# Modulated normalization, gated linear scan mixing and block-quantized gated feed-forward layer

A Trainium2 kernel in Tile, and a series of changes to it. Each change is traced through the code, then its result is given.

The first phase walks 64 slots (16 token blocks of 512 tokens, four feature groups each) and three closing ones: `mix` runs split F16 matmuls on `T` into PSUM banks, then `gates`, `scan`, `read_out` and `residual` finish the group one or more slots later. `start` prepares slot 0: it loads the projection weights into `scratch`, scales each column of groups 0 and 1 by its inverse norm through `square_qkva`, `sum_qkva`, `inverse_qkva` and `spread_qkva`, and splits the result into high and low F16 halves in `wqT`; slots 1 and 2 finish this for groups 2 and 3. The later slots also block-quantize the feed-forward weights, which take over the slots of `scratch`. The second phase runs the quantized feed-forward on 64 token tiles and adds the result to `out`. `tc.manual_schedule` keeps the printed order on all five engines, and the dependency tracking of tiles supplies the waits between engines and the release of slots.

## The inputs

The reference program's inputs, by name, type and shape:

~~~text
L0_attn_x: float32 [2, 4096, 512]
L0_attn_W_qkva: float32 [1536, 512]
L0_attn_gamma: float32 [512]
L0_ffn_w_gate: float32 [1408, 512]
L0_ffn_w_up: float32 [1408, 512]
L0_ffn_w_down: float32 [512, 1408]
L0_c: float32 [2, 512]
L0_wmod: float32 [512, 3072]
~~~

## The kernel

This version passes the check below.

~~~python
from contextlib import ExitStack
import concourse.bass as bass
import concourse.tile as tile
from concourse import mybir
from concourse._compat import with_exitstack
from concourse.masks import make_identity
F32 = mybir.dt.float32
F16 = mybir.dt.float16
BF16 = mybir.dt.bfloat16
U16 = mybir.dt.uint16
AF = mybir.ActivationFunctionType
ALU = mybir.AluOpType
AX = mybir.AxisListType
PSUM = bass.MemoryType.PSUM
DRAM = bass.MemoryType.DRAM
P = 128
D = 512
KC = D // P
B = 2
N = 4096
INTER = 1408
IC = INTER // P
QB = 16
NBX = D // QB
NBH = INTER // QB
TB = 512
BPB = N // TB
NBLK = B * BPB
NT = B * N // P
CHUNKS = [(0, 512), (512, 1024), (1024, 1408)]
WIDE = [(j, n1 - n0) for j, (n0, n1) in enumerate(CHUNKS)]
TIE = 1.0 + 3.0 * 2.0**-23
UNTIE = 1.0 - 3.0 * 2.0**-23
MAGIC = 2.0**22
FLOOR = 1.25 * MAGIC
WPEAK = 2.0**11
XGAIN = 2.0**8
@with_exitstack
def tile_adaln_block(
    ctx: ExitStack,
    tc: tile.TileContext,
    x: bass.AP,
    w_qkva: bass.AP,
    gamma: bass.AP,
    w_gate: bass.AP,
    w_up: bass.AP,
    w_down: bass.AP,
    c: bass.AP,
    wmod: bass.AP,
    out: bass.AP,
):
    nc = tc.nc
    V, A, G, T, S = nc.vector, nc.scalar, nc.gpsimd, nc.tensor, nc.sync
    const = ctx.enter_context(tc.tile_pool(name="const", bufs=1))
    work = ctx.enter_context(tc.tile_pool(name="work", bufs=2))
    small = ctx.enter_context(tc.tile_pool(name="small", bufs=3))
    dram = ctx.enter_context(tc.tile_pool(name="dram", bufs=1, space=DRAM))
    psm = ctx.enter_context(tc.tile_pool(name="psm", bufs=1, space=PSUM))
    pst = ctx.enter_context(tc.tile_pool(name="pst", bufs=2, space=PSUM))
    modd = [dram.tile([B, D], F32, name=f"modd_{s}") for s in range(6)]
    def ctile(shape, dtype, name, tag=None):
        return const.tile(shape, dtype, name=name, tag=tag or name)
    def bank(j, shape=(P, TB)):
        return psm.tile(list(shape), F32, name="mm", tag=f"mm{j}")
    def side(shape):
        return pst.tile(list(shape), F32, name="sd", tag="sd")
    mhalf = ctile([P, 4], F32, "mhalf")
    V.memset(mhalf, -0.5)
    phalf = ctile([P, 4], F32, "phalf")
    V.memset(phalf, 0.5)
    ugu = ctile([P, 2], F32, "ugu")
    ud = ctile([P, 1], F32, "ud")
    def blocks(ap):
        return ap.rearrange("p (b k) -> p b k", k=QB)
    def spread(ap, nb):
        return ap.unsqueeze(2).to_broadcast([P, nb, QB])
    def flat(ap):
        return ap.rearrange("p a d -> p (a d)")
    ring = None
    def quant(src, sb, rt, nb, hl, late=False):
        inv = small.tile([P, nb], F32, name="inv", tag=f"inv{nb}", bufs=2)
        V.reciprocal(inv, sb)
        sh = small.tile([P, nb], BF16, name="sh", tag=f"sh{nb}", bufs=2)
        A.activation(sh, sb, AF.Copy, scale=rt)
        yield
        pool, w = (ring, INTER) if nb == NBH else (work, D)
        xn = pool.tile([P, w], F32, name="xn", tag=f"xn{w}", bufs=1)[:, : nb * QB]
        V.tensor_tensor(blocks(xn), blocks(src), spread(inv, nb), ALU.mult)
        sl = small.tile([P, nb], F32, name="sl", tag=f"sl{nb}", bufs=2)
        V.scalar_tensor_tensor(
            out=sl, in0=sb, scalar=rt, in1=sh, op0=ALU.mult, op1=ALU.subtract
        )
        she = pool.tile([P, w], BF16, name="she", tag=f"she{w}", bufs=1)[:, : nb * QB]
        if not late:
            A.activation(blocks(she), spread(sh, nb), AF.Copy, scale=WPEAK)
        yield
        a = src
        A.activation(a, xn, AF.Abs, scale=MAGIC)
        if late:
            A.activation(blocks(she), spread(sh, nb), AF.Copy, scale=WPEAK)
        sle = pool.tile([P, w], F16, name="sle", tag=f"sle{w}", bufs=1)[:, : nb * QB]
        A.activation(blocks(sle), spread(sl, nb), AF.Copy, scale=WPEAK)
        yield
        V.scalar_tensor_tensor(out=xn, in0=a, scalar=FLOOR, in1=xn, op0=ALU.max, op1=ALU.add)
        yield
        nq = hl[:, 0, :]
        V.scalar_tensor_tensor(out=nq, in0=a, scalar=FLOOR, in1=xn, op0=ALU.max, op1=ALU.subtract)
        yield
        V.tensor_tensor(hl[:, 1, :], nq, sle, ALU.mult)
        yield
        V.tensor_tensor(nq, nq, she, ALU.mult)
    def run(steps):
        for _ in steps:
            pass
    def act_scales(am, nb, gain, ncol, got):
        sb = small.tile([P, nb], F32, name="sb", tag=f"sb{nb}", bufs=2)
        V.tensor_scalar(sb, am, 6e-12, TIE / 6.0, ALU.max, ALU.mult)
        rms = small.tile([P, 1], F32, name="rms", tag=f"rms{nb}")
        V.tensor_reduce(rms, sb, AX.X, ALU.max)
        rt = small.tile([P, 1], F32, name="rt", tag=f"rt{nb}")
        V.reciprocal(rt, rms)
        u = small.tile([P, ncol], F32, name="u", tag=f"u{nb}", bufs=5)
        A.activation(u, gain, AF.Copy, scale=rms)
        got += [sb, rt, u]
    def block_max(am, src):
        V.tensor_reduce(
            am, src.rearrange("p (b k) -> p b k", k=QB), AX.X, ALU.max, apply_absolute_value=True
        )
    def moments(xt):
        st = small.tile([P, 6], F32, name="st", tag="st")
        V.bn_stats(st, xt)
        return st
    def mean_rstd(st):
        mv = small.tile([P, 2], F32, name="mv", tag="mv", bufs=5)
        V.bn_aggr(mv, st)
        rstd = small.tile([P, 1], F32, name="rstd", tag="rstd", bufs=5)
        G.tensor_scalar(rstd, mv[:, 1:2], 1e-5, None, ALU.add)
        G.tensor_tensor(rstd, rstd, mhalf[:, 0:1], ALU.pow)
        return mv[:, 0:1], rstd
    def center(xt, mean, scale):
        h = load_tile()
        V.scalar_tensor_tensor(
            out=h, in0=xt, scalar=mean, in1=scale, op0=ALU.subtract, op1=ALU.mult
        )
        return h
    def shift(h, rstd, by):
        V.scalar_tensor_tensor(out=h, in0=h, scalar=rstd, in1=by, op0=ALU.mult, op1=ALU.add)
    def new_hl():
        return work.tile([P, 2, D], F16, name="hl", tag="hl", bufs=4)
    def load_tile():
        return work.tile([P, D], F32, name="ld", tag="ld", bufs=6)
    pa = ExitStack()
    apool = pa.enter_context(tc.tile_pool(name="apool", bufs=1))
    def atile(shape, dtype, name, bufs=1):
        return apool.tile(shape, dtype, name=name, tag=name, bufs=bufs)
    scratch = [ctile([P, INTER * KC], F32, f"scratch{j}", tag=f"weights{j}") for j in range(3)]
    def piece(j, n, w):
        return scratch[j][:, n * D : (n + w) * D]
    wm = {}
    for s, (j, n) in {1: (0, 0), 0: (0, KC), 2: (1, 0), 3: (1, KC), 4: (0, 0), 5: (0, KC)}.items():
        wm[s] = piece(j, n, KC).rearrange("p (k e) -> p k e", k=KC)
    def group(e):
        j, n = (2, 3 * e) if e < 3 else (1, 2 * KC)
        return piece(j, n, 3).rearrange("p (k f) -> p k f", k=KC)
    wq = [group(e) for e in range(KC)]
    spare = scratch[2].bitcast(BF16)[:, 18 * D : 22 * D]
    wsq = spare[:, : KC * 3 * P].rearrange("p (k f) -> p k f", k=KC)
    diag = spare[:, KC * 3 * P : (KC + 1) * 3 * P].rearrange("p (a f) -> p a f", a=3)
    cT = atile([P, KC, B], F32, "cT")
    sc = atile([P, KC, B], F32, "sc")
    gT = atile([P, KC], F32, "gT")
    ident = atile([P, P], BF16, "ident")
    ones = atile([P, P], BF16, "ones")
    with nc.allow_non_contiguous_dma(reason="c is 4 KB"):
        for b in range(B):
            S.dma_start(cT[:, :, b], c[b].rearrange("(k p) -> p k", p=P))
    warm = atile([P, 4], F32, "warm")
    A.activation(warm, mhalf, AF.Sigmoid)
    A.activation(sc, cT, AF.Sigmoid)
    V.tensor_mul(sc, sc, cT)
    make_identity(nc, ident)
    V.tensor_scalar(ident, ident, 1.0 / XGAIN, None, ALU.mult)
    V.memset(ones, 1.0)
    def load_mod(s, pieces=1):
        w = KC // pieces
        for k in range(0, KC, w):
            S.dma_start(
                wm[s][:, k : k + w, :],
                wmod[k * P : (k + w) * P, s * D : (s + 1) * D].rearrange("(k p) e -> p k e", p=P),
            )
    def mod_spread(s, b):
        pm = side((P, D))
        for k in range(KC):
            T.matmul(
                pm,
                sc[:, k, b : b + 1].to_broadcast([P, P]),
                wm[s][:, k, :],
                start=k == 0,
                stop=k == KC - 1,
            )
        return pm
    def mod_rows(s):
        pm = side((P, D))
        for k in range(KC):
            T.matmul(pm[:B, :], sc[:, k, :], wm[s][:, k, :], start=k == 0, stop=k == KC - 1)
        return s, pm[:B, :]
    def mod_columns(s):
        pm = side((P, KC, B))
        for e in range(KC):
            for k in range(KC):
                T.matmul(
                    pm[:, e, :],
                    wm[s][:, k, e * P : (e + 1) * P],
                    sc[:, k, :],
                    start=k == 0,
                    stop=k == KC - 1,
                )
        return pm
    def signed_floor(dst, src, mag):
        A.activation(mag, src, AF.Abs)
        V.tensor_scalar(dst, src, 0.0, 2.0, ALU.is_ge, ALU.mult)
        V.tensor_scalar(mag, mag, 0.25, None, ALU.max)
        V.scalar_tensor_tensor(
            out=dst, in0=dst, scalar=1.0, in1=mag, op0=ALU.subtract, op1=ALU.mult
        )
    def mod_store(s, pm, tag="row"):
        row = apool.tile([B, D], F32, name="row", tag=tag, bufs=1)
        if s == 5:
            signed_floor(row, pm, apool.tile([B, D], F32, name="mag", tag="y", bufs=3))
        else:
            A.activation(row, pm, AF.Copy, bias=1.0 if s in (1, 4) else 0.0)
        G.dma_start(modd[s], row)
    def mod_load(s, b, tag):
        t = ctile([P, D], F32, f"mod{s}_{b}", tag=tag)
        S.dma_start(t, modd[s][b : b + 1, :].to_broadcast([P, D]))
        return t
    wqT = [atile([P, 2, KC, 3, P], F16, f"wqT{e}") for e in range(KC)]
    us = atile([P, KC, 3], F32, "us")
    rs = atile([P, KC, 3], BF16, "rs")
    gq = atile([P, KC, B], F32, "gq")
    def load_qkva(e):
        for k in range(0, KC, 2):
            S.dma_start(wq[e][:, k : k + 2], w_qkva[e][:, k : k + 2])
    def square_qkva(e, k):
        A.activation(wsq[:, k, :], wq[e][:, k, :], AF.Square, scale=gT[:, k : k + 1])
    def sum_qkva(e, ps):
        for part in range(3):
            for k in range(KC):
                T.matmul(
                    ps[:, part : part + 1],
                    wsq[:, k, part * P : (part + 1) * P],
                    ones[:, :1],
                    start=k == 0,
                    stop=k == KC - 1,
                )
        return ps
    def inverse_qkva(e, ps):
        V.tensor_scalar(
            us[:, e, :], ps, 1e-36, 2.0**-28 / (XGAIN * XGAIN), ALU.max, ALU.mult
        )
        G.tensor_tensor(rs[:, e, :], us[:, e, :], mhalf[:, :3], ALU.pow)
        V.tensor_tensor(
            diag,
            ident.unsqueeze(1).to_broadcast([P, 3, P]),
            rs[:, e, :].unsqueeze(2).to_broadcast([P, 3, P]),
            ALU.mult,
        )
        V.reciprocal(us[:, e, :], rs[:, e, :])
    def spread_qkva(e, ps):
        T.matmul(ps, ones, diag.rearrange("p a f -> p (a f)"), start=True, stop=True)
        return ps
    def scale_qkva(e, k, ps):
        w = wq[e][:, k, :]
        V.scalar_tensor_tensor(
            out=w, in0=w, scalar=gT[:, k : k + 1], in1=ps, op0=ALU.mult, op1=ALU.mult
        )
    def parts_qkva(e, k):
        return (wqT[e][:, n, k : k + 2].rearrange("p k a f -> p k (a f)") for n in range(2))
    def hi_qkva(e, k):
        hi, _ = parts_qkva(e, k)
        A.copy(hi, wq[e][:, k : k + 2, :])
    def lo_qkva(e, k):
        hi, lo = parts_qkva(e, k)
        V.tensor_tensor(lo, wq[e][:, k : k + 2, :], hi, ALU.subtract)
    PARTS = (2, 1, 0)
    xld, xstat, xh, xrows = {}, {}, {}, {}
    def norm_load(g):
        i, t = divmod(g, KC)
        if i not in xrows:
            xrows[i] = apool.tile([P, KC, D], F32, name="xr", tag="xr", bufs=4)
        xld[g] = xrows[i][:, t, :]
        b, t0 = divmod(g * P, N)
        S.dma_start(xld[g], x[b, t0 : t0 + P, :])
    def norm_moments(g):
        xstat[g] = moments(xld[g])
    def norm_stats(g):
        xstat[g] = mean_rstd(xstat[g])
    def norm_center(g):
        xh[g] = center(xld.pop(g), xstat[g][0], ca[g * P // N])
    def norm_shift(g, by=None):
        shift(xh[g], xstat.pop(g)[1], sa[g * P // N] if by is None else by)
    def norm_square(g):
        h = xh[g]
        sq = work.tile([P, D], BF16, name="sq", tag="sq", bufs=1)
        ss = small.tile([P, 1], F32, name="ss", tag="ss")
        A.activation(sq, h, AF.Square, accum_out=ss)
        xh[g] = h, ss
    def norm_gain(g, engine=V):
        h, ss = xh[g]
        engine.tensor_scalar(ss, ss, 1e-24, 1.0 / (D * XGAIN * XGAIN), ALU.max, ALU.mult)
        rn = small.tile([P, 1], F32, name="rn", tag="rn")
        G.tensor_tensor(rn, ss, mhalf[:, 0:1], ALU.pow)
        xh[g] = h, rn
    def norm_hi(g):
        h, rn = xh[g]
        hl = new_hl()
        A.activation(hl[:, 0, :], h, AF.Copy, scale=rn)
        xh[g] = h, rn, hl
    def norm_lo(g, xT):
        h, rn, hl = xh.pop(g)
        V.scalar_tensor_tensor(
            out=hl[:, 1, :], in0=h, scalar=rn, in1=hl[:, 0, :], op0=ALU.mult, op1=ALU.subtract
        )
        t = g % KC
        S.dma_start_transpose(xT[:, :, t * P : (t + 1) * P], flat(hl))
    def new_xT():
        return apool.tile([P, 2 * KC, TB], F16, name="xT", tag="xT", bufs=2)
    carry = [None] * KC
    PASSES = [(0, 0), (0, 1), (1, 0)]
    def mix(i, xT, e, got):
        ps = [bank(3 * (e % 2) + j) for j in range(3)]
        got.append((i, e, ps))
        width = P if i == 0 and e == 0 else TB
        for t in range(0, TB, width):
            for pp, part in zip(ps, PARTS):
                n = 0
                for k in range(KC):
                    for wp, xp in PASSES:
                        T.matmul(
                            pp[:, t : t + width],
                            wqT[e][:, wp, k, part, :],
                            xT[:, xp * KC + k, t : t + width],
                            start=n == 0,
                            stop=n == 3 * KC - 1,
                        )
                        n += 1
                yield
    def gates(i, e, ps):
        sig = apool.tile([P, TB], F32, name="sig", tag="sig", bufs=1)
        A.activation(sig, ps[0], AF.Sigmoid, scale=us[:, e, 2:3])
        return i, e, ps, sig
    def scan(i, e, ps, sig):
        y = apool.tile([P, TB], F32, name="y", tag="y", bufs=3)
        init = 0.0 if i % BPB == 0 else carry[e]
        V.tensor_tensor_scan(out=y, data0=sig, data1=ps[1], initial=init, op0=ALU.mult, op1=ALU.add)
        if i % BPB != BPB - 1:
            cy = small.tile([P, 1], F32, name="cy", tag="cy", bufs=8)
            A.copy(cy, y[:, TB - 1 : TB])
            carry[e] = cy
        return i, e, ps, y
    def read_out(i, e, ps, y):
        b = i // BPB
        V.scalar_tensor_tensor(
            out=y, in0=ps[2], scalar=gq[:, e, b : b + 1], in1=y, op0=ALU.mult, op1=ALU.mult
        )
        return i, e, y
    def halves(i, e, y):
        yh = apool.tile([P, 2, TB], U16, name="yh", tag="yh", bufs=1)
        A.copy(yh, y.bitcast(U16).rearrange("p (t h) -> p h t", h=2))
        yt = apool.tile([P, 2, KC, P], U16, name="yt", tag="yt", bufs=2)
        S.dma_start_transpose(
            yt.rearrange("p h t e -> p (h t) e"), yh.rearrange("p h t -> p (h t)")
        )
        return i, e, y, yt
    def joined(i, e, y, yt):
        A.copy(
            y.bitcast(U16).rearrange("p (t e h) -> p t e h", t=KC, h=2),
            yt.rearrange("p h t e -> p t e h"),
        )
        return i, e, y
    def residual(i, e, y):
        xs = xrows[i][:, :, e * P : (e + 1) * P]
        G.tensor_tensor(xs, xs, y.rearrange("p (t e) -> p t e", t=KC), ALU.add)
        b, t0 = divmod(i * TB, N)
        G.dma_start(
            out[b, t0 : t0 + TB, e * P : (e + 1) * P].rearrange("(t p) d -> p t d", p=P), xs
        )
    am_g = [atile([P, NBX], F32, f"amg_{i}") for i in range(IC)]
    am_u = [atile([P, NBX], F32, f"amu_{i}") for i in range(IC)]
    am_d = [[atile([P, w // QB], F32, f"amd_{i}_{j}") for j, w in WIDE] for i in range(KC)]
    gsum = atile([P, 3], F32, "gsum")
    rwk = atile([P, 3], F32, "rwk")
    def load_rows(w, i):
        wt = load_tile()
        S.dma_start(wt, w[i * P : (i + 1) * P, :])
        return wt
    def load_down(i, j):
        n0, n1 = CHUNKS[j]
        wt = load_tile()[:, : n1 - n0]
        S.dma_start(wt, w_down[i * P : (i + 1) * P, n0:n1])
        return wt
    def weight_max(wt, am, col, first):
        block_max(am, wt)
        V.tensor_scalar(am, am, 6e-12, TIE / 6.0, ALU.max, ALU.mult)
        if first:
            V.tensor_reduce(gsum[:, col : col + 1], am, AX.X, ALU.max)
        else:
            m = small.tile([P, 1], F32, name="gm", tag="gm")
            V.tensor_reduce(m, am, AX.X, ALU.max)
            V.tensor_tensor(gsum[:, col : col + 1], gsum[:, col : col + 1], m, ALU.max)
    gmax = dram.tile([P, 3], F32, name="gmax")
    peaks = []
    def collect_max():
        G.dma_start(gmax, gsum)
    def spread_max():
        gall = apool.tile([P, P, 3], F32, name="gall", tag="row", bufs=1)
        G.dma_start(gall, gmax.unsqueeze(0).to_broadcast([P, P, 3]))
        peaks.append(gall)
    def finish_max():
        gs = small.tile([P, 3], F32, name="gs", tag="gs", bufs=1)
        V.tensor_reduce(gs, peaks.pop().rearrange("p q c -> p c q"), AX.X, ALU.max)
        V.reciprocal(rwk, gs)
        un = UNTIE * UNTIE / (WPEAK * WPEAK)
        V.tensor_scalar(ugu, gs[:, 0:2], un, None, ALU.mult)
        V.tensor_scalar(ud, gs[:, 2:3], un, None, ALU.mult)
    wts = {}
    def weights(name, j, shape):
        if name not in wts:
            wts[name] = ctile(shape, F16, name, tag=f"weights{j}")
        return wts[name]
    def quant_rows(wt, i, am, col):
        dst = weights(("wgT", "wuT")[col], col, [P, 2 * KC, INTER])
        hl = new_hl()
        yield from quant(wt, am, rwk[:, col : col + 1], NBX, hl, late=True)
        S.dma_start_transpose(dst[:, :, i * P : (i + 1) * P], flat(hl))
    def wd_chunk(wp, k):
        j = k * P // 512
        n0, n1 = CHUNKS[j]
        return 2 * (n0 // P) + wp * ((n1 - n0) // P) + k - n0 // P
    def quant_down(wt, i, j):
        n0, n1 = CHUNKS[j]
        w = n1 - n0
        dst = weights("wdT", 2, [P, 2 * IC, D])
        hl = new_hl().rearrange("p a d -> p (a d)")[:, : 2 * w]
        yield from quant(
            wt,
            am_d[i][j],
            rwk[:, 2:3],
            w // QB,
            hl.rearrange("p (a d) -> p a d", a=2),
            late=True,
        )
        c = wd_chunk(0, n0 // P)
        S.dma_start_transpose(dst[:, c : c + 2 * w // P, i * P : (i + 1) * P], hl)
    plan = []
    rows = [(i, col, w, ams) for i in range(IC) for col, w, ams in ((0, w_gate, am_g), (1, w_up, am_u))]
    for n in range(0, len(rows), 2):
        plan.append([("max", r) for r in rows[n : n + 2]])
    downs = [(i, j) for i in range(KC) for j, _ in WIDE]
    for n in range(0, len(downs), 2):
        plan.append([("maxd", r) for r in downs[n : n + 2]])
    plan.append([("collect", None)])
    plan.append([("spread", None)])
    plan.append([("finish", None)])
    for n, r in enumerate(rows):
        plan.append([("rows", r)])
    for r in downs:
        plan.append([("down", r)])
    def load_units(items):
        got = []
        for kind, arg in items:
            if kind in ("max", "rows"):
                got.append((kind, arg, load_rows(arg[2], arg[0])))
            elif kind in ("maxd", "down"):
                got.append((kind, arg, load_down(*arg)))
            else:
                got.append((kind, arg, None))
        return got
    def prep_gain(e):
        for part in (0, 1):
            V.tensor_tensor(
                gq[:, e, :], gq[:, e, :], us[:, e, part : part + 1].to_broadcast([P, B]), ALU.mult
            )
    qx, x1s, xst, gbs = {}, {}, {}, {}
    mods = {}
    def mods_for(b):
        if b not in mods:
            mods[b] = (mod_load(4, b, f"mod_c{b}"), mod_load(3, b, f"mod_s{b}"))
        return mods[b]
    def load_x1(i):
        x1 = load_tile()
        b, t0 = divmod(i * P, N)
        S.dma_start(x1, out[b, t0 : t0 + P, :])
        return x1
    def stats_x(x1):
        sq = work.tile([P, D], BF16, name="sq", tag="sq", bufs=1)
        nm = small.tile([P, 1], F32, name="nm", tag="nm", bufs=5)
        A.activation(sq, x1, AF.Copy, scale=-1.0 / D, accum_out=nm)
        sq = work.tile([P, D], BF16, name="sq", tag="sq", bufs=1)
        ss = small.tile([P, 1], F32, name="vs", tag="vs")
        A.activation(sq, x1, AF.Square, bias=nm, accum_out=ss)
        rstd = small.tile([P, 1], F32, name="rstd", tag="rstd", bufs=5)
        G.tensor_scalar(rstd, ss, 1.0 / D, 1e-5, ALU.mult, ALU.add)
        G.tensor_tensor(rstd, rstd, mhalf[:, 0:1], ALU.pow)
        return nm, rstd
    def quant_x(i, x1, st):
        scale, by = mods_for(i * P // N)
        nm, rstd = st
        h = x1
        V.scalar_tensor_tensor(out=h, in0=h, scalar=nm, in1=scale, op0=ALU.add, op1=ALU.mult)
        yield
        shift(h, rstd, by)
        yield
        am = small.tile([P, NBX], F32, name="amx", tag="amx")
        block_max(am, h)
        yield
        got = []
        act_scales(am, NBX, ugu, 2, got)
        sb, rt, u = got
        hl = new_hl()
        yield from quant(h, sb, rt, NBX, hl)
        x2T = work.tile([P, 2 * KC, P], F16, name="x2T", tag="x2T", bufs=3)
        S.dma_start_transpose(x2T, flat(hl))
        qx[i] = x2T, u
    class Unit:
        def __init__(self, kind, arg, wt):
            self.kind, self.arg, self.wt = kind, arg, wt
            self.step = 0
            if kind == "rows":
                i, col, _, ams = arg
                self.gen = quant_rows(wt, i, ams[i], col)
            elif kind == "down":
                self.gen = quant_down(wt, *arg)
        def advance(self, pos):
            if self.kind in ("rows", "down"):
                if pos == self.step:
                    next(self.gen, None)
                    self.step += 1
            elif pos == 3:
                if self.kind == "max":
                    i, col, _, ams = self.arg
                    weight_max(self.wt, ams[i], col, i == 0)
                elif self.kind == "maxd":
                    i, j = self.arg
                    weight_max(self.wt, am_d[i][j], 2, self.arg == (0, 0))
                elif self.kind == "collect":
                    collect_max()
                elif self.kind == "spread":
                    spread_max()
                else:
                    finish_max()
                self.step = 7
    ca = [ctile([P, D], F32, "ca0", tag="mod_c0"), None]
    sa = [ctile([P, D], F32, "sa0", tag="mod_s0"), None]
    def start(first):
        def load_mod_piece(s, k):
            S.dma_start(wm[s][:, k, :], wmod[k * P : (k + 1) * P, s * D : (s + 1) * D])
        S.dma_start(gT, gamma.rearrange("(k p) -> p k", p=P))
        load_qkva(0)
        norm_load(0)
        load_mod(1, KC)
        load_mod(0, KC)
        norm_load(1)
        norm_load(2)
        norm_load(3)
        load_qkva(1)
        for k in range(KC):
            square_qkva(0, k)
        w0 = sum_qkva(0, bank(3)[:, :3])
        pc = mod_spread(1, 0)
        inverse_qkva(0, w0)
        b0 = spread_qkva(0, bank(4)[:, : 3 * P])
        ps = mod_spread(0, 0)
        r1 = mod_rows(1)
        r0 = mod_rows(0)
        norm_moments(0)
        norm_stats(0)
        A.activation(ca[0], pc, AF.Copy, bias=1.0)
        for k in range(0, KC, 2):
            scale_qkva(0, k, b0)
            scale_qkva(0, k + 1, b0)
            hi_qkva(0, k)
        norm_center(0)
        for k in range(0, KC, 2):
            lo_qkva(0, k)
        norm_shift(0, ps)
        A.copy(sa[0], ps)
        norm_square(0)
        norm_gain(0, G)
        norm_moments(1)
        norm_stats(1)
        norm_center(1)
        norm_hi(0)
        norm_shift(1)
        norm_square(1)
        norm_gain(1, G)
        norm_lo(0, xT)
        load_qkva(2)
        step(first, 3)
        norm_moments(2)
        norm_stats(2)
        norm_hi(1)
        for k in range(KC):
            square_qkva(1, k)
        norm_center(2)
        norm_lo(1, xT)
        w1 = sum_qkva(1, bank(5)[:, :3])
        step(first, 3)
        norm_shift(2)
        norm_square(2)
        norm_gain(2, G)
        load_mod_piece(2, 0)
        load_mod_piece(2, 1)
        norm_moments(3)
        norm_stats(3)
        norm_hi(2)
        norm_center(3)
        norm_lo(2, xT)
        load_mod_piece(2, 2)
        load_mod_piece(2, 3)
        norm_shift(3)
        norm_square(3)
        norm_gain(3, G)
        inverse_qkva(1, w1)
        b1 = spread_qkva(1, bank(3)[:, : 3 * P])
        step(first, 3)
        mod_store(*r1, tag="yh")
        norm_hi(3)
        mod_store(*r0)
        scale_qkva(1, 0, b1)
        scale_qkva(1, 1, b1)
        hi_qkva(1, 0)
        norm_lo(3, xT)
        norm_load(KC)
        load_qkva(3)
        norm_load(KC + 1)
        norm_load(KC + 2)
        step(first, 3)
        scale_qkva(1, 2, b1)
        scale_qkva(1, 3, b1)
        hi_qkva(1, 2)
        for k in range(KC):
            square_qkva(2, k)
        w2 = sum_qkva(2, side((P, 3)))
        for k in range(0, KC, 2):
            lo_qkva(1, k)
        norm_moments(KC)
        norm_stats(KC)
        norm_center(KC)
        inverse_qkva(2, w2)
        norm_shift(KC)
        norm_square(KC)
        norm_gain(KC, G)
        norm_moments(KC + 1)
        norm_stats(KC + 1)
    def step(gen, n=1):
        for _ in range(n):
            if gen is not None:
                next(gen, None)
    units, coming = [], []
    gate = rows = None
    joining = []
    NS = NBLK * KC
    MODS = {8: 3, 11: 4, 14: 5}
    plan = [[]] * (KC + 1) + plan
    order = tc.manual_schedule(engines={V.engine, A.engine, G.engine, S.engine, T.engine})
    with order:
        xT = new_xT()
        for slot in range(NS + 3):
            i, e = divmod(slot, KC)
            if e == 0 and slot < NS:
                if slot:
                    xT = nxT
                nxT = new_xT() if i + 1 < NBLK else None
            units, coming = coming, load_units(plan[slot]) if slot < len(plan) else []
            g = slot + KC
            if g + 3 < NT:
                norm_load(g + 3)
            got = []
            turns = mix(i, xT, e, got) if slot < NS else None
            if slot == 0:
                start(turns)
            elif slot == 1:
                spread_ps = spread_qkva(2, side((P, 3 * P)))
                step(turns, 2)
            else:
                step(turns, 3)
            cur = got[0] if slot < NS else None
            late = rows
            rows = None
            if slot == 0:
                cols = mod_columns(2)
            elif slot in MODS:
                rows = mod_rows(MODS[slot])
            if gate is not None:
                gate = gates(*gate)
            if len(joining) == 2 or slot >= NS + 2:
                residual(*joined(*joining.pop(0)))
            if g < NT:
                norm_hi(g)
            if slot == 1:
                for k in range(KC):
                    square_qkva(3, k)
                sum_ps = sum_qkva(3, side((P, 3)))
                step(turns)
            if slot in (1, 2):
                for k in range(0, KC, 2):
                    scale_qkva(slot + 1, k, spread_ps)
                    scale_qkva(slot + 1, k + 1, spread_ps)
                    hi_qkva(slot + 1, k)
            if gate is not None:
                gate = scan(*gate)
            if slot == 1:
                signed_floor(gq, cols, atile([P, KC, B], F32, "mag"))
                prep_gain(0)
            if g + 2 < NT:
                norm_moments(g + 2)
            if gate is not None:
                gate = read_out(*gate)
            if slot in (1, 2):
                for k in range(0, KC, 2):
                    lo_qkva(slot + 1, k)
            if slot == 1:
                inverse_qkva(3, sum_ps)
                spread_ps = spread_qkva(3, side((P, 3 * P)))
            if g < NT:
                norm_lo(g, nxT)
            if gate is not None:
                joining.append(halves(*gate))
            if g + 2 < NT:
                norm_stats(g + 2)
            for u in units:
                u.advance(1)
            if g + 1 < NT:
                norm_center(g + 1)
            for u in units:
                u.advance(2)
                u.advance(3)
            if g + 1 < NT:
                norm_shift(g + 1)
                norm_square(g + 1)
            for u in units:
                u.advance(4)
            coming = [Unit(*c_) for c_ in coming]
            for u in coming:
                u.advance(0)
            if g + 1 < NT:
                norm_gain(g + 1, G)
            for u in units:
                u.advance(5)
                u.advance(6)
            assert all(u.step == 7 for u in units)
            if 0 < slot < KC:
                prep_gain(slot)
            if slot + 2 in MODS:
                load_mod(MODS[slot + 2])
            if late is not None:
                mod_store(*late)
            if slot == KC + 1:
                ca[1] = mod_load(1, 1, "mod_c1")
                sa[1] = mod_load(0, 1, "mod_s1")
            if slot == NS // 2 + KC:
                mods_for(0)
            if slot == NS // 2 + KC + 2:
                gbs[0] = mod_load(5, 0, "mod_gb")
            if slot in (NS - 6, NS - 5):
                for n in range(2):
                    n += 2 * (slot - NS + 6)
                    x1s[n] = load_x1(n)
            if NS - 5 <= slot < NS - 1:
                n = slot - NS + 5
                xst[n] = stats_x(x1s[n])
                if n in (1, 2):
                    run(quant_x(n - 1, x1s.pop(n - 1), xst.pop(n - 1)))
            gate = cur
    tc.no_sync_barrier()
    wgT, wuT, wdT = wts["wgT"], wts["wuT"], wts["wdT"]
    pa.close()
    ring = ctx.enter_context(tc.tile_pool(name="ring", bufs=2))
    def products(i):
        x2T, u = qx.pop(i)
        pairs = []
        for j, (n0, n1) in enumerate(CHUNKS):
            pair = []
            for m, wt in enumerate((wgT, wuT)):
                pp = bank(2 * j + m)
                n = 0
                for k in range(KC):
                    for xp, wp in PASSES:
                        T.matmul(
                            pp[:, : n1 - n0],
                            x2T[:, xp * KC + k, :],
                            wt[:, wp * KC + k, n0:n1],
                            start=n == 0,
                            stop=n == 3 * KC - 1,
                        )
                        n += 1
                pair.append(pp)
            pairs.append(pair)
        return pairs, u, ring.tile([P, INTER], F32, name="hid", tag="hid", bufs=2)
    def silu(j, pairs, u, hid):
        w = CHUNKS[j][1] - CHUNKS[j][0]
        sl = ring.tile([P, 512], F32, name="silu", tag="silu")
        A.activation(sl[:, :w], pairs[j][0][:, :w], AF.Silu, scale=u[:, 0:1])
        return sl
    def gated(j, sl, pairs, u, hid):
        n0, n1 = CHUNKS[j]
        V.scalar_tensor_tensor(
            out=hid[:, n0:n1],
            in0=pairs[j][1][:, : n1 - n0],
            scalar=u[:, 1:2],
            in1=sl[:, : n1 - n0],
            op0=ALU.mult,
            op1=ALU.mult,
        )
    def quant_h(i, hid):
        am = small.tile([P, NBH], F32, name="amh", tag="amh")
        block_max(am, hid)
        got = []
        act_scales(am, NBH, ud, 1, got)
        sb, rt, u = got
        hl = ring.tile([P, 2, INTER], F16, name="hhl", tag="hhl", bufs=2)
        yield from quant(hid, sb, rt, NBH, hl)
        hT = ring.tile([P, 2 * IC, P], F16, name="hT", tag="hT", bufs=3)
        S.dma_start_transpose(hT, flat(hl))
        qh[i] = hT, u
    def down(i):
        hT, u = qh.pop(i)
        pd = side((P, D))
        n = 0
        for k in range(IC):
            for hp, wp in PASSES:
                T.matmul(
                    pd,
                    hT[:, hp * IC + k, :],
                    wdT[:, wd_chunk(wp, k), :],
                    start=n == 0,
                    stop=n == 3 * IC - 1,
                )
                n += 1
        return i, pd, u
    def finish(i, pd, u):
        b, t0 = divmod(i * P, N)
        if b not in gbs:
            t = ring.tile([P, D], F32, name="mod_gb1", tag="mod_gb1", bufs=1)
            S.dma_start(t, modd[5][b : b + 1, :].to_broadcast([P, D]))
            gbs[b] = t
        o = ring.tile([P, D], F32, name="o", tag="o", bufs=3)
        def scaled(d):
            V.scalar_tensor_tensor(
                out=o[:, d], in0=pd[:, d], scalar=u, in1=gbs[b][:, d], op0=ALU.mult, op1=ALU.mult
            )
        if i < NT - 1:
            scaled(slice(0, D))
            G.dma_start(out[b, t0 : t0 + P, :], o, accum_op=ALU.add)
            return
        for d0 in range(0, D, D // 2):
            d = slice(d0, d0 + D // 2)
            scaled(d)
            V.tensor_tensor(o[:, d], o[:, d], last_x1[:, d], ALU.add)
            S.dma_start(out[b, t0 : t0 + P, d], o[:, d])
    LAG, LEAD = 2, 2
    qh = {}
    with tc.manual_schedule(engines={V.engine, A.engine, G.engine, S.engine, T.engine}):
        h = None
        ended = []
        for i in range(NT):
            last = i == NT - 1
            work_i = products(i)
            downs = [] if i == NT - 2 else [i - LAG - 1, i - LAG] if last else [i - LAG]
            ending, ended = ended, [down(d) for d in downs if d >= 0]
            x = None
            if i + LEAD < NT:
                x = quant_x(i + LEAD, x1s.pop(i + LEAD), xst.pop(i + LEAD))
            if i + LEAD + 2 < NT:
                x1s[i + LEAD + 2] = load_x1(i + LEAD + 2)
            step(x, 2)
            step(h)
            step(h)
            step(h, 2)
            sl = silu(0, *work_i)
            step(x)
            if i + LEAD + 1 < NT and i > 0:
                xst[i + LEAD + 1] = stats_x(x1s[i + LEAD + 1])
            step(x)
            gated(0, sl, *work_i)
            step(x)
            sl = silu(1, *work_i)
            step(x)
            for e in ending:
                finish(*e)
            step(x, 4)
            gated(1, sl, *work_i)
            gated(2, silu(2, *work_i), *work_i)
            h = quant_h(i, work_i[2])
            step(h, 3)
        step(h, 2)
        last_x1 = load_x1(NT - 1)
        finish(*ended.pop(0))
        step(h, 3)
        ended.append(down(NT - 2))
        finish(*ended.pop(0))
        ended.append(down(NT - 1))
        for e in ended:
            finish(*e)
_TC = dict(schedule_with_timeline_sim=True)
_INS = [
    "L0_attn_x",
    "L0_attn_W_qkva",
    "L0_attn_gamma",
    "L0_ffn_w_gate",
    "L0_ffn_w_up",
    "L0_ffn_w_down",
    "L0_c",
    "L0_wmod",
]
_OUTS = [((B, N, D), "float32")]
def kernel(**inputs):
    import numpy as _np
    import concourse.bacc as _bacc
    import concourse.tile as _tile
    from concourse import mybir as _mybir
    from concourse.bass_utils import run_bass_kernel_spmd as _run
    nc = _bacc.Bacc("TRN2", target_bir_lowering=False, num_devices=1)
    arrays, args = {}, []
    for name in _INS:
        a = _np.asarray(inputs[name])
        if name == "L0_attn_W_qkva":
            a = a.reshape(3, KC, P, KC, P).transpose(1, 4, 3, 0, 2).reshape(KC, P, KC, 3 * P)
        a = _np.ascontiguousarray(a)
        arrays[f"in_{name}_dram"] = a
        args.append(
            nc.dram_tensor(
                f"in_{name}_dram", a.shape, _mybir.dt.from_np(a.dtype), kind="ExternalInput"
            ).ap()
        )
    for i, (shape, dtype) in enumerate(_OUTS):
        dt = _mybir.dt.from_np(_np.dtype(dtype))
        args.append(nc.dram_tensor(f"out_{i}_dram", shape, dt, kind="ExternalOutput").ap())
    with _tile.TileContext(nc, **_TC) as tc:
        tile_adaln_block(tc, *args)
    r = _run(nc, [arrays], core_ids=[0])
    got = tuple(r.results[0][f"out_{i}_dram"] for i in range(len(_OUTS)))
    return got[0]
~~~

## The check

Each version is built for the chip and then run in the instruction-level simulator with its race detector on. The run must end, and the outputs must be finite and agree with the reference within bounds. A version can fail by a data race (a PSUM bank conflict among them), a semaphore race, a deadlock, NaN or inf, wrong values, a read of memory that it has not written, or a refusal by the build. The simulator fills memory that was never written with NaN and refuses most reads of bytes that still belong to an earlier tile. Tile gives a tile its slot at its first write; tiles of one tag take their slots in the order in which the code first writes them, while other ready work may be reordered; a deadlock over slots is found when the kernel is built.

## Change 1, to the kernel above

~~~diff
--- before.py
+++ after.py
@@ -627,9 +627,10 @@
         mod_store(*r1, tag="yh")
         norm_hi(3)
         mod_store(*r0)
-        scale_qkva(1, 0, b1)
-        scale_qkva(1, 1, b1)
-        hi_qkva(1, 0)
+        for k in range(0, KC, 2):
+            scale_qkva(1, k, b1)
+            scale_qkva(1, k + 1, b1)
+            hi_qkva(1, k)
         norm_lo(3, xT)
         norm_load(KC)
         load_qkva(3)
~~~

The change replaces the two scalings and the `hi_qkva(1, 0)` call that follow `mod_store(*r0)` in `start` with a loop that scales and splits all four `k` of `wq[1]` there. Two things are to be checked: whether each `wq[1][:, k, :]` is multiplied by `gT` and `b1` exactly once over the whole of `start`, and whether `b1` keeps its slot of `bank(3)` until its last reader.

`inverse_qkva` turns a column's sum of squares S into a factor: `2.0**-28 / (XGAIN * XGAIN)`, the power of -0.5 and the `1.0 / XGAIN` in `ident` make `b1` equal to 2^14/√S, up to BF16 rounding. One `scale_qkva` therefore leaves every entry at or below about 16384, with a root mean square of 16384/√512 = 724 over the 512 rows. The new loop does this for k = 0 to 3. Behind the next `step(first, 3)` the lines `scale_qkva(1, 2, b1)`, `scale_qkva(1, 3, b1)` and `hi_qkva(1, 2)` still stand, and `scale_qkva` works in place (`out=w, in0=w`). So k = 2 and 3 are multiplied twice.

With an even gamma the second factor is 724/rms(w), and the root mean square becomes 2^19/rms(w). That exceeds the F16 limit of 65504 for any weights with rms below 8. The second `hi_qkva(1, 2)` casts these values and stores infinities in `wqT[1]`.

`b1` itself stays valid. Slot 0's `mix` uses banks 0 to 2, and the next `mm3` tile is first written in slot 1, after the last scaling.

Verdict: it produces NaN or inf.

Result: the version produced NaN or inf.

~~~text
NonfiniteError: wqT1_108 has 97285 nonfinite elements, 98.96341959635416%
~~~

## Change 2, to the kernel above

~~~diff
--- before.py
+++ after.py
@@ -171,6 +171,9 @@
     gT = atile([P, KC], F32, "gT")
     ident = atile([P, P], BF16, "ident")
     ones = atile([P, P], BF16, "ones")
+    make_identity(nc, ident)
+    V.tensor_scalar(ident, ident, 1.0 / XGAIN, None, ALU.mult)
+    V.memset(ones, 1.0)
     with nc.allow_non_contiguous_dma(reason="c is 4 KB"):
         for b in range(B):
             S.dma_start(cT[:, :, b], c[b].rearrange("(k p) -> p k", p=P))
@@ -178,9 +181,6 @@
     A.activation(warm, mhalf, AF.Sigmoid)
     A.activation(sc, cT, AF.Sigmoid)
     V.tensor_mul(sc, sc, cT)
-    make_identity(nc, ident)
-    V.tensor_scalar(ident, ident, 1.0 / XGAIN, None, ALU.mult)
-    V.memset(ones, 1.0)
     def load_mod(s, pieces=1):
         w = KC // pieces
         for k in range(0, KC, w):
@@ -594,11 +594,11 @@
         norm_shift(1)
         norm_square(1)
         norm_gain(1, G)
+        norm_moments(2)
+        norm_stats(2)
         norm_lo(0, xT)
         load_qkva(2)
         step(first, 3)
-        norm_moments(2)
-        norm_stats(2)
         norm_hi(1)
         for k in range(KC):
             square_qkva(1, k)
@@ -615,6 +615,8 @@
         norm_stats(3)
         norm_hi(2)
         norm_center(3)
+        inverse_qkva(1, w1)
+        b1 = spread_qkva(1, bank(3)[:, : 3 * P])
         norm_lo(2, xT)
         load_mod_piece(2, 2)
         load_mod_piece(2, 3)
@@ -627,18 +629,16 @@
         mod_store(*r1, tag="yh")
         norm_hi(3)
         mod_store(*r0)
-        scale_qkva(1, 0, b1)
-        scale_qkva(1, 1, b1)
-        hi_qkva(1, 0)
+        for k in range(0, KC, 2):
+            scale_qkva(1, k, b1)
+            scale_qkva(1, k + 1, b1)
+            hi_qkva(1, k)
         norm_lo(3, xT)
         norm_load(KC)
         load_qkva(3)
         norm_load(KC + 1)
         norm_load(KC + 2)
         step(first, 3)
-        scale_qkva(1, 2, b1)
-        scale_qkva(1, 3, b1)
-        hi_qkva(1, 2)
         for k in range(KC):
             square_qkva(2, k)
         w2 = sum_qkva(2, side((P, 3)))
@@ -646,8 +646,8 @@
             lo_qkva(1, k)
         norm_moments(KC)
         norm_stats(KC)
+        inverse_qkva(2, w2)
         norm_center(KC)
-        inverse_qkva(2, w2)
         norm_shift(KC)
         norm_square(KC)
         norm_gain(KC, G)
@@ -703,11 +703,6 @@
                     square_qkva(3, k)
                 sum_ps = sum_qkva(3, side((P, 3)))
                 step(turns)
-            if slot in (1, 2):
-                for k in range(0, KC, 2):
-                    scale_qkva(slot + 1, k, spread_ps)
-                    scale_qkva(slot + 1, k + 1, spread_ps)
-                    hi_qkva(slot + 1, k)
             if gate is not None:
                 gate = scan(*gate)
             if slot == 1:
@@ -717,12 +712,6 @@
                 norm_moments(g + 2)
             if gate is not None:
                 gate = read_out(*gate)
-            if slot in (1, 2):
-                for k in range(0, KC, 2):
-                    lo_qkva(slot + 1, k)
-            if slot == 1:
-                inverse_qkva(3, sum_ps)
-                spread_ps = spread_qkva(3, side((P, 3 * P)))
             if g < NT:
                 norm_lo(g, nxT)
             if gate is not None:
@@ -739,6 +728,16 @@
             if g + 1 < NT:
                 norm_shift(g + 1)
                 norm_square(g + 1)
+            if slot in (1, 2):
+                for k in range(0, KC, 2):
+                    scale_qkva(slot + 1, k, spread_ps)
+                    scale_qkva(slot + 1, k + 1, spread_ps)
+                    hi_qkva(slot + 1, k)
+                for k in range(0, KC, 2):
+                    lo_qkva(slot + 1, k)
+                if slot == 1:
+                    inverse_qkva(3, sum_ps)
+                    spread_ps = spread_qkva(3, side((P, 3 * P)))
             for u in units:
                 u.advance(4)
             coming = [Unit(*c_) for c_ in coming]
~~~

The change builds `ident` and `ones` earlier, adds an earlier `inverse_qkva(1, w1)` and spread, and regroups the scaling and splitting of `wq[1]` to `wq[3]`. Two things are to be checked: whether running `inverse_qkva(1, w1)` and its spread twice leaves `us`, `diag` and `b1` correct, and whether `wqT[2]` and `wqT[3]` are complete, with `side` slots free in order, before their `mix` reads them.

`inverse_qkva(1, w1)` starts from `ps`, here `w1` in `bank(5)`, and overwrites `us`, `rs` and `diag` in turn. No step takes an old value as input, and `bank(5)` is not reused before slot 1, so the second pass yields the same numbers. Its `diag` write waits for the first spread's matmul. The second `bank(3)` tile follows the first, which has no reader, and `start=True` overwrites: the Trainium skill's PSUM page says a `first_mm` matmul replaces the data. `b1` is correct, and the loop scales each k of `wq[1]` once.

For group 2, scaling, `hi_qkva` and `lo_qkva` now end in slot 1, ahead of slot 2's `mix`; group 3 ends in slot 2, ahead of slot 3's.

The `sd` tag has two slots. The spread for group 2 follows `w2`, read by `inverse_qkva(2, w2)` in `start`. `sum_ps` follows `cols`, read by `signed_floor` in slot 1, which waits on nothing behind `sum_ps`. The spread for group 3 follows the spread for group 2, whose last reader `scale_qkva` is printed before it.

Verdict: it passes the check.

Result: the version passed the check.

## Change 3, to the kernel above

~~~diff
--- before.py
+++ after.py
@@ -163,7 +163,7 @@
         j, n = (2, 3 * e) if e < 3 else (1, 2 * KC)
         return piece(j, n, 3).rearrange("p (k f) -> p k f", k=KC)
     wq = [group(e) for e in range(KC)]
-    spare = scratch[2].bitcast(BF16)[:, 18 * D : 22 * D]
+    spare = piece(2, 9, 2).bitcast(BF16)
     wsq = spare[:, : KC * 3 * P].rearrange("p (k f) -> p k f", k=KC)
     diag = spare[:, KC * 3 * P : (KC + 1) * 3 * P].rearrange("p (a f) -> p a f", a=3)
     cT = atile([P, KC, B], F32, "cT")
@@ -171,6 +171,9 @@
     gT = atile([P, KC], F32, "gT")
     ident = atile([P, P], BF16, "ident")
     ones = atile([P, P], BF16, "ones")
+    make_identity(nc, ident)
+    V.tensor_scalar(ident, ident, 1.0 / XGAIN, None, ALU.mult)
+    V.memset(ones, 1.0)
     with nc.allow_non_contiguous_dma(reason="c is 4 KB"):
         for b in range(B):
             S.dma_start(cT[:, :, b], c[b].rearrange("(k p) -> p k", p=P))
~~~

The change takes `spare` as a bitcast of `piece(2, 9, 2)` and adds an earlier construction of `ident` and `ones` ahead of the existing one. Two things are to be checked: whether `ident` holds the identity scaled by `1.0 / XGAIN` exactly once when `inverse_qkva` reads it, and whether `spare` covers bytes of `scratch[2]` that no `wq` group uses.

`ident` is now written by `make_identity`, scaled, written by `make_identity` again and scaled again. In the kernel as printed, `make_identity` receives a tile that nothing has written, and `V.tensor_scalar(ident, ident, 1.0 / XGAIN, None, ALU.mult)` then reads all of it. The function must therefore set every element without using old contents. The second call erases the first factor, and the second scaling enters 1/256 once. `ones` receives 1.0 twice. Apart from the scaling itself, the only reader of `ident` is `inverse_qkva`, first called in `start`, behind both rounds, and tile dependencies order these writes and reads.

`scratch[2]` has INTER * KC = 5632 F32 columns, which is 11 * D. The groups `wq[0]`, `wq[1]` and `wq[2]` take columns 0 to 4608, and `wq[3]` lies in `scratch[1]`. `piece(2, 9, 2)` is columns 4608 to 5632, free of all four, and its 1024 F32 columns become 2048 BF16 elements. `wsq` uses 0 to 1536 and `diag` 1536 to 1920, so both fit side by side.

Verdict: it passes the check.

Result: the version passed the check.

## Change 4, on top of change 2

~~~diff
--- before.py
+++ after.py
@@ -564,15 +564,15 @@
         norm_load(2)
         norm_load(3)
         load_qkva(1)
-        for k in range(KC):
-            square_qkva(0, k)
         w0 = sum_qkva(0, bank(3)[:, :3])
         pc = mod_spread(1, 0)
-        inverse_qkva(0, w0)
         b0 = spread_qkva(0, bank(4)[:, : 3 * P])
         ps = mod_spread(0, 0)
         r1 = mod_rows(1)
         r0 = mod_rows(0)
+        for k in range(KC):
+            square_qkva(0, k)
+        inverse_qkva(0, w0)
         norm_moments(0)
         norm_stats(0)
         A.activation(ca[0], pc, AF.Copy, bias=1.0)
@@ -620,12 +620,10 @@
         norm_lo(2, xT)
         load_mod_piece(2, 2)
         load_mod_piece(2, 3)
+        step(first, 3)
         norm_shift(3)
         norm_square(3)
         norm_gain(3, G)
-        inverse_qkva(1, w1)
-        b1 = spread_qkva(1, bank(3)[:, : 3 * P])
-        step(first, 3)
         mod_store(*r1, tag="yh")
         norm_hi(3)
         mod_store(*r0)
~~~

The change places the `square_qkva(0, k)` loop and `inverse_qkva(0, w0)` after the modulation matmuls, drops the later `inverse_qkva(1, w1)` and its spread, and moves a `step(first, 3)` earlier. Two things are to be checked: whether `wsq` and `diag` are written before `sum_qkva(0, ...)` and `spread_qkva(0, ...)` read them, and whether the moved `step` reads only columns of `xT` already written.

`sum_qkva(0, bank(3)[:, :3])` multiplies `wsq[:, k, part * P : (part + 1) * P]` by `ones` on `T`. `wsq` lies in `spare`, the F32 columns 4608 to 5632 of `scratch[2]`. Its only writer is `square_qkva`. The loads into `scratch[2]` issued before, `load_qkva(0)` and `load_qkva(1)`, fill columns 0 to 3072 only. With the loop printed after `r0 = mod_rows(0)`, nothing has written `wsq` when the first of these matmuls reads it. Dependencies follow the printed order, so the later `square_qkva(0, k)` is a write after a read and waits for the matmuls; it cannot supply them.

The same holds for `diag`: `spread_qkva(0, ...)` reads it before `inverse_qkva(0, w0)` writes it. That matmul stands behind the sum on `T`, so the read of `wsq` in `scratch[2]` is met first.

The moved `step(first, 3)` is the third of four and takes columns 256 to 384 of `xT`. `norm_lo(2, xT)` writes exactly these and is printed before it, so this place holds. The kernel still stops at `sum_qkva`, on bytes never written.

Verdict: it reads memory that it has not written, or goes out of bounds.

Result: the version read memory that it had not written, or went out of bounds.

~~~text
RuntimeError: Attempt to read data for sbuf tensor scratch2_89 (id: 12) accessed memory that's uninitialized
~~~

## Change 5, on top of change 2

~~~diff
--- before.py
+++ after.py
@@ -620,12 +620,10 @@
         norm_lo(2, xT)
         load_mod_piece(2, 2)
         load_mod_piece(2, 3)
+        step(first, 3)
         norm_shift(3)
         norm_square(3)
         norm_gain(3, G)
-        inverse_qkva(1, w1)
-        b1 = spread_qkva(1, bank(3)[:, : 3 * P])
-        step(first, 3)
         mod_store(*r1, tag="yh")
         norm_hi(3)
         mod_store(*r0)
~~~

The change removes the later of two `inverse_qkva(1, w1)` and `spread_qkva(1, ...)` pairs and moves the `step(first, 3)` after it ahead of `norm_shift(3)`. Two things are to be checked: whether the matmuls of the moved `step` read only columns of `xT` that `norm_lo(2, xT)` or earlier calls wrote, and whether the remaining `b1` in `bank(3)` stays valid until `scale_qkva(1, 3, b1)`.

For i = 0 and e = 0, `mix` sets `width` to P and yields after each of three parts, so each `step(first, 3)` consumes one block of 128 columns of `xT`. The four calls take 0 to 128, 128 to 256, 256 to 384 and 384 to 512. `norm_lo(t, xT)` writes block t. The moved call is the third; `norm_lo(0, xT)`, `norm_lo(1, xT)` and `norm_lo(2, xT)` are all printed before it, and tile dependencies make `T` wait for the transpose. It touches nothing of `norm_lo(3, xT)`, which precedes the fourth call.

The remaining `inverse_qkva(1, w1)` stands behind `norm_center(3)`, after `w1` was summed in `bank(5)`, and its spread writes `b1` in `bank(3)`. The earlier tile of tag `mm3`, `w0`, was last read by `inverse_qkva(0, w0)`. Slot 0's `mix` uses tags `mm0` to `mm2`. The next `mm3` tile is first written by slot 1's `mix`, printed after `start` and so after `scale_qkva(1, 3, b1)`, and the slot is released only after that reader. `b1` stays valid.

Verdict: it passes the check.

Result: the version passed the check.

## Change 6, on top of change 5

~~~diff
--- before.py
+++ after.py
@@ -181,6 +181,9 @@
     A.activation(warm, mhalf, AF.Sigmoid)
     A.activation(sc, cT, AF.Sigmoid)
     V.tensor_mul(sc, sc, cT)
+    make_identity(nc, ident)
+    V.tensor_scalar(ident, ident, 1.0 / XGAIN, None, ALU.mult)
+    V.memset(ones, 1.0)
     def load_mod(s, pieces=1):
         w = KC // pieces
         for k in range(0, KC, w):
~~~

The change adds a second `make_identity`, scaling of `ident` and memset of `ones` after `V.tensor_mul(sc, sc, cT)`, keeping the earlier ones. Two things are to be checked: whether the second `make_identity` rewrites all of `ident`, so that the factor `1.0 / XGAIN` enters once, and whether every reader of `ident` and `ones` is ordered after these second writes.

`ident` is filled and scaled before the load of `cT`, then filled and scaled again behind `V.tensor_mul(sc, sc, cT)`. The first `make_identity` gets a tile that nothing has written, and the next line reads the whole tile to scale it. The function must therefore set every element from nothing. The second call does the same and wipes out the earlier scaling, so the single scaling behind it leaves 1/256 on the diagonal, once.

The readers are few. Apart from its own scaling, `ident` is read only in `inverse_qkva`, where `diag` is formed. `ones` is read only in `sum_qkva`, as `ones[:, :1]`, and in `spread_qkva`. All three are called from `start` or from the slot loop, which are printed after both rounds. The repeated writes overlap the earlier writes of the same two tiles, so they are ordered after them, and each reader waits for the last write to its tile. `ones` holds 1.0 after either memset. Nothing reads either tile for the weights between the two rounds, so `diag` and the spreads keep their values.

Verdict: it passes the check.

Result: the version passed the check.

## Change 7, on top of change 5

~~~diff
--- before.py
+++ after.py
@@ -701,6 +701,11 @@
                     square_qkva(3, k)
                 sum_ps = sum_qkva(3, side((P, 3)))
                 step(turns)
+            if slot in (1, 2):
+                for k in range(0, KC, 2):
+                    scale_qkva(slot + 1, k, spread_ps)
+                    scale_qkva(slot + 1, k + 1, spread_ps)
+                    hi_qkva(slot + 1, k)
             if gate is not None:
                 gate = scan(*gate)
             if slot == 1:
~~~

The change adds, before `scan` in slots 1 and 2, a loop that calls `scale_qkva` and `hi_qkva` for `slot + 1`, and leaves the loop after `norm_square(g + 1)` as it was. Two things are to be checked: whether `spread_ps` keeps its `sd` slot until its last reader, and whether each `wq[slot + 1][:, k, :]` is multiplied by `gT` and `spread_ps` exactly once.

In slot 1, `spread_ps` is the `sd` tile of `spread_qkva(2, side((P, 3 * P)))`. The next `sd` tile, `sum_ps`, takes the other of two slots, and the spread for group 3 takes this one back only after `scale_qkva` has read it for the last time. That spread is printed behind both loops, so `spread_ps` is valid in each, and its slot causes no trouble.

Both loops call `scale_qkva(slot + 1, k, spread_ps)` for k = 0 to 3, and `scale_qkva` has `out=w, in0=w`. In slot 1 `wq[2]` is multiplied before `scan` and again behind `norm_square(g + 1)`. The factor is 2^14/√S for a column's sum of squares S, so the first pass gives entries with a root mean square of 16384/√512 = 724.

With an even gamma the second pass multiplies by 724/rms(w), which gives 2^19/rms(w). Weights with rms below 8 pass the F16 limit of 65504. The second loop's `hi_qkva(2, 0)` casts them, and `wqT[2]` receives infinities, one slot ahead of the `mix` that reads it.

Verdict: it produces NaN or inf.

Result: the version produced NaN or inf.

~~~text
NonfiniteError: wqT2_109 has 97572 nonfinite elements, 99.25537109375%
~~~

## Change 8, to the kernel above

~~~diff
--- before.py
+++ after.py
@@ -594,11 +594,11 @@
         norm_shift(1)
         norm_square(1)
         norm_gain(1, G)
+        norm_moments(2)
+        norm_stats(2)
         norm_lo(0, xT)
         load_qkva(2)
         step(first, 3)
-        norm_moments(2)
-        norm_stats(2)
         norm_hi(1)
         for k in range(KC):
             square_qkva(1, k)
@@ -636,9 +636,6 @@
         norm_load(KC + 1)
         norm_load(KC + 2)
         step(first, 3)
-        scale_qkva(1, 2, b1)
-        scale_qkva(1, 3, b1)
-        hi_qkva(1, 2)
         for k in range(KC):
             square_qkva(2, k)
         w2 = sum_qkva(2, side((P, 3)))
@@ -646,8 +643,8 @@
             lo_qkva(1, k)
         norm_moments(KC)
         norm_stats(KC)
+        inverse_qkva(2, w2)
         norm_center(KC)
-        inverse_qkva(2, w2)
         norm_shift(KC)
         norm_square(KC)
         norm_gain(KC, G)
~~~

The change moves `norm_moments(2)` and `norm_stats(2)` before `norm_lo(0, xT)`, removes the second-half `scale_qkva` and `hi_qkva` calls for `wq[1]`, and puts `inverse_qkva(2, w2)` before `norm_center(KC)`. Two things are to be checked: whether `wqT[1]` is written for every `k` before `lo_qkva(1, k)` and `mix` read it, and whether `diag` is free when `inverse_qkva(2, w2)` rewrites it.

`hi_qkva(1, k)` writes the high half of `wqT[1]` for rows k and k + 1 of the KC = 4 chunks. For this group only `hi_qkva(1, 0)` is left in `start`, so chunks 0 and 1 are written. The lines `scale_qkva(1, 2, b1)`, `scale_qkva(1, 3, b1)` and `hi_qkva(1, 2)` were the only ones to scale chunks 2 and 3 and to write their high half, and `wqT[1]` is a tile of its own tag whose high half has no other writer. The loop over `lo_qkva(1, k)` still runs for k = 0 and k = 2. It computes `wq[e][:, k : k + 2, :]` minus `hi`. For k = 0 the operand exists. For k = 2 `hi` is `wqT[1][:, 0, 2:4]`, which nothing has written, and the subtraction on `V` reads it. Slot 1's `mix` would read the same half, but comes later.

`diag` was last read by `spread_qkva(1, bank(3)[:, : 3 * P])`, printed before `inverse_qkva(2, w2)`, and the rewrite waits for that matmul. `norm_center(KC)` does not touch it, so the new order is harmless. The fault stands at `lo_qkva(1, 2)`, in `wqT[1]`.

Verdict: it reads memory that it has not written, or goes out of bounds.

Result: the version read memory that it had not written, or went out of bounds.

~~~text
RuntimeError: Attempt to read data for sbuf tensor wqT1_108 (id: 20) accessed memory that's uninitialized
~~~
